# A change to a kernel

A Trainium2 kernel in raw Bass. Each change is traced through the code before it is run; then its result is given, and at the end why.

## The inputs

The reference program's inputs, by name, type and shape:

~~~text
L0_attn_x: float32 [8, 512, 128]
L0_attn_ln_g: float32 [128]
L0_attn_ln_b: float32 [128]
L0_attn_w_xproj: float32 [128, 192]
L0_attn_w_dt: float32 [64, 128]
L0_attn_b_dt: float32 [128]
L0_attn_A_log: float32 [128, 64]
L0_attn_D_ssm: float32 [128]
L0_attn_w_ssm_out: float32 [128, 128]
L0_attn_wq: float32 [128, 128]
L0_attn_wk: float32 [128, 32]
L0_attn_wv: float32 [128, 32]
L0_attn_wo: float32 [128, 128]
L0_attn_rel_bias: float32 [65, 16]
L0_attn_w_wm: float32 [128, 128]
L0_attn_b_wm: float32 [128]
L0_attn_episodic: float32 [1, 512, 16]
L0_attn_w_dc1: float32 [16, 64]
L0_attn_b_dc1: float32 [64]
L0_attn_w_dc2: float32 [64, 128]
L0_attn_b_dc2: float32 [128]
L0_attn_w_imp: float32 [128, 1]
L0_attn_b_imp: float32 [1]
L0_attn_w_conv: float32 [128, 4]
L0_attn_b_conv: float32 [128]
L0_ffn_kernel: float32 [128, 128]
L0_ffn_bias: float32 [128]
L0_ffn_a: float32 [128, 16]
L0_ffn_b: float32 [16, 128]
~~~

## The kernel

This version passes the check below. Parts that the changes do not touch are left out, as marked.

~~~python
from contextlib import ExitStack
import concourse.bass as bass
from concourse import mybir
F32 = mybir.dt.float32
BF16 = mybir.dt.bfloat16
ALU = mybir.AluOpType
ACT = mybir.ActivationFunctionType
AX = mybir.AxisListType
NB = 8
L = 512
D = 128
NT = L // 128
H, KVH, HD = 16, 4, 8
REP = H // KVH
W = 32
NBLK = L // W
HALO = W
LP = L + 2 * HALO
NS = 64
DTR = 64
SE = 512
CD = 16
TAPS = 4
RANK = 16
EPS = 1e-5
MASKED = -1.0e9
BIG = 3.0e38
UNITS = D // 2
PAIRS = UNITS // 2
GROUPS = UNITS // 4
RW_ATTN, RW_SSM, RW_CONV, RW_MEM, MEM_MIX = 0.2, 0.45, 0.15, 0.2, 0.3
ROUND = 12582912.0
RELPAD = 160
PRE = {n: i for i, n in enumerate(["xaT", "xnT", "dti", "dtpre", "B", "C", "q", "k", "v"])}
MEM = {n: i for i, n in enumerate(["es0", "conv", "es1", "pt0", "es2", "pt1", "es3", "pt2", "pt3"])}
TAIL = {n: i for i, n in enumerate(["proj", "back", "zT", "ffn"])}
N_PRE, N_MEM, N_TAIL = len(PRE), len(MEM), len(TAIL)
JOB_AT = {12: ("t", "back"), 14: ("p", "xaT"), 15: ("p", "xnT"), 17: ("t", "zT"), 18: ("t", "ffn"),
          22: ("p", "dti"), 23: ("p", "dtpre"), 27: ("p", "B"), 29: ("p", "C"), 31: ("m", "es0"),
          37: ("m", "conv"), 39: ("m", "es1"), 41: ("m", "pt0"), 44: ("m", "es2"), 47: ("m", "pt1"),
          48: ("m", "es3"), 51: ("p", "q"), 52: ("m", "pt2"), 55: ("m", "pt3"), 56: ("p", "k"),
          62: ("p", "v")}
EMPTY_LAG = 0
N_EARLY = 6
JOB_SLOT = {name: s for s, (_, name) in JOB_AT.items()}
AT = {
    "reduce": 3, "y_copy": 2, "project": 0, "proj_copy": 11, "residual": 13, "aggr2": 15, "root2": 13,
    "normalise2": 16, "output": 20,
    "ln_stats": 0, "ln_aggr": 2, "ln_root": 4, "ln_apply": 11, "scale_xn": 12, "softplus_exp": 23, "sum": 26,
    "softplus_logs": 25, "rounding": 27, "log1p": 25, "dt": 25, "u": 28, "high": 35, "r0": 36, "r1": 37,
    "mid": 41, "lo0": 41, "lo1": 43,
    "y_start": 5, "tanh": 37, "gate": 39,
}
SETUP_AT = 5
M_MAX_LAG, M_EXP_LAG, M_NORM_LAG = 1, 1, 4
SCORES_AT = {33 * k // 10: k for k in range(NBLK)}
BIAS_LAG, EXP_LAG, INV_LAG, NORM_LAG, PT_LAG, PT_COPY_LAG, PV_LAG, AO_COPY_LAG = 2, (3, 4), 6, 5, 10, 10, 12, 12
AHEAD = 2
def block_at(s, lag):
    return SCORES_AT.get(s - lag)
def memory_tile_at(s, lag):
    fam, name = JOB_AT.get(s - lag, ("", ""))
    return int(name[2]) if name[:2] == "es" else None
LN = {n: i + 1 for i, n in enumerate(
    ["stats", "aggr", "ve", "r", "vr", "vrr", "ve2", "r2", "xa", "xn"])}
N_LN = len(LN)
SP = {n: i + 1 for i, n in enumerate(
    ["abs", "relu", "exp", "sum", "ln", "lost", "log1p", "dt", "u", "hi0", "hi1", "r0", "r1", "mid0",
     "mid1", "lo0", "lo1"])}
N_SP = len(SP)
CV = {n: i + 1 for i, n in enumerate(["v", "tanh", "cs"])}
N_CV = len(CV)
L2 = {n: i + 1 for i, n in enumerate(["x1", "stats", "aggr", "ve", "r", "z"])}
N_L2 = len(L2)
N_PARTS_DMA = 24
N_PROJ = 3 + 4 + REP
N_Q_DMA = KVH * REP
N_V_DMA = 12
def hybrid_block_kernel(nc, x, ln_g, ln_b, w_xproj, w_dt, b_dt, A_log, D_ssm, w_ssm_out, wq, wk, wv,
                        wo, rel_bias, w_wm, b_wm, episodic, w_dc1, b_dc1, w_dc2, b_dc2, w_conv,
                        b_conv, ffn_w, ffn_bias, ffn_a, ffn_b, rel_dram, out):
    ctx = ExitStack()
    with ctx:
        def sb(name, shape, dt=F32):
            return ctx.enter_context(nc.sbuf_tensor(name, shape, dt))
        def sem(name):
            return ctx.enter_context(nc.semaphore(name))
        bank = [ctx.enter_context(nc.psum_tensor(f"bank{i}", [128, 512], F32)) for i in range(8)]
        dtP, uP, yP, sP, ptP, jobP = bank[0:2], bank[2:4], bank[4], bank[5], bank[6], bank[7]
        ident = sb("ident", [128, 128])
        sel_bc = sb("sel_bc", [96, GROUPS, 2, NS], BF16)
        sel_red = sb("sel_red", [128, GROUPS, 32])
        mhalf = sb("mhalf", [128, NT])
        eps_t = sb("eps_t", [128, NT])
        w_dti = sb("w_dti", [D, DTR])
# ... lines 96 to 112 left out
        alog2 = sb("alog2", [D, 2, NS])
        A_rep = sb("A_rep", [128, UNITS])
        epi = sb("epi", [128, 4, CD])
        w_dc1_s = sb("w_dc1_s", [CD, 64])
# ... lines 117 to 122 left out
        wf = sb("wf", [D, D])
        wf_abs = sb("wf_abs", [D, D])
        wmax = sb("wmax", [D, 1])
        wmax1 = sb("wmax1", [1, 1])
        ones_row = sb("ones_row", [1, 128])
        wsc = sb("wsc", [128, 4])
        W2 = sb("W2", [D, D])
        fa = sb("fa", [D, RANK])
        faT = sb("faT", [RANK, D])
        fb = sb("fb", [RANK, D])
        bias_row = sb("bias_row", [1, D])
        x_sb = sb("x_sb", [128, NB, NT, D])
        st = sb("st", [128, NT, 6])
        mv = sb("mv", [128, NT, 2])
        ve = sb("ve", [128, NT])
        rr = sb("rr", [128, NT])
        vr = sb("vr", [128, NT])
        rr2 = sb("rr2", [128, NT])
        xa = sb("xa", [128, NT, D])
        xn = sb("xn", [128, NT, D])
        xaT = [sb(f"xaT{p}", [D, LP]) for p in range(2)]
        xnT = sb("xnT", [D, L])
        B2 = [sb(f"B2_{p}", [128, L]) for p in range(2)]
        C2 = [sb(f"C2_{p}", [128, L]) for p in range(2)]
        sp_e, sp_r = (t[:, :, :].rearrange("p t d -> p (t d)") for t in (xn, xa))
        sp_l = sb("sp_l", [D, L])
        sp_t = sb("sp_t", [D, L])
        uv = sb("uv", [D, L])
        kn = uv[0:KVH * HD, :]
        dti, dtv, res = sp_l[0:DTR, :], sp_t, (sp_e, sp_r)
        parts = [sb(f"parts{i}", [D, 3, L], BF16) for i in range(2)]
        spread = [[sb(f"spread{i}_{p}", [96, 4, L], BF16) for p in range(2)] for i in range(2)]
        qn = sb("qn", [H * HD, L])
        v_tok = sb("v_tok", [128, NT, KVH, 32])
        q4 = sb("q4", [128, NBLK, REP, W])
        k4 = sb("k4", [128, KVH, LP])
        vw = sb("vw", [3 * W, NBLK, KVH, 32])
        dA = sb("dA", [128, 4, L])
        dbx = sb("dbx", [128, 3, L])
        hst = sb("hst", [128, 4, L])
        prod = sb("prod", [128, 8, L])
        yT = sb("yT", [D, L])
        s_sb = sb("s_sb", [128, 2, KVH, 3 * W])
        nmax = sb("nmax", [128, 2, KVH])
        prob = sb("prob", [128, 4, KVH, 3 * W])
        psum_r = sb("psum_r", [128, 4, KVH])
        pinv = sb("pinv", [128, 4, KVH])
        probT = sb("probT", [3 * W, KVH, 128])
        ao4 = sb("ao4", [128, REP, L])
        mmx = sb("mmx", [128, NT])
        msum = sb("msum", [128, NT])
        minv = sb("minv", [128, NT])
        mprob = sb("mprob", [128, 2, SE])
        mprobT = sb("mprobT", [128, 4, L])
        epiT, hidT, decT = mprobT[0:CD, 0, :], mprobT[0:64, 1, :], mprobT[:, 2, :]
        cv_v = sb("cv_v", [D, L])
        cv_a = sb("cv_a", [D, L])
        cs = sb("cs", [D, L])
        fT = sb("fT", [D, L])
        x1 = sb("x1", [128, NT, D])
        outb = sb("outb", [128, NT, D])
        st2 = sb("st2", [128, NT, 6])
        mv2 = sb("mv2", [128, NT, 2])
        vz = sb("vz", [128, NT])
        rz = sb("rz", [128, NT])
        zT, z = fT, outb
        x_in = [sem(f"x_in{i}") for i in range(2)]
        w_first, w_in = sem("w_first"), sem("w_in")
        a_in = sem("a_in")
        rel_out, bias_in = sem("rel_out"), sem("bias_in")
        bias_done = sem("bias_done")
        pool_zeros = sem("pool_zeros")
        w_scaled = sem("w_scaled")
        const_ready = sem("const_ready")
        init = sem("init")
        dt_ready, u_ready = sem("dt_ready"), sem("u_ready")
        exp_done, dbx_done, scan_done = sem("exp_done"), sem("dbx_done"), sem("scan_done")
        prod_done, red_done, y_started, y_evac = sem("prod_done"), sem("red_done"), sem("y_started"), sem("y_evac")
        s_ready, s_max = sem("s_ready"), sem("s_max")
# ... lines 202 to 205 left out
        ln_step, sp_step, cv_step, l2_step = sem("ln_step"), sem("sp_step"), sem("cv_step"), sem("l2_step")
        parts_in, k_in, v_in = sem("parts_in"), sem("k_in"), sem("v_in")
        q0_in, q_in = sem("q0_in"), sem("q_in")
        m_max, m_exp, m_inv, m_norm = sem("m_max"), sem("m_exp"), sem("m_inv"), sem("m_norm")
        out_ready, out_done = sem("out_ready"), sem("out_done")
        COUNT = {"p": N_PRE, "m": N_MEM, "t": N_TAIL}
        INDEX = {"p": PRE, "m": MEM, "t": TAIL}
        def wait(eng, s, value):
            if isinstance(value, int) and value <= 0:
                return
            eng.wait_ge(s, value)
        def job_count(fam, B, name):
            return B * COUNT[fam] + INDEX[fam][name] + 1
        def column(v):
            return v.rearrange("(p a) -> p a", a=1)
        def job_bank(front, name):
            return bank[4 + PRE[name] % 4] if front else jobP
        def wait_job(eng, fam, B, name):
            wait(eng, ready[fam], job_count(fam, B, name))
# ... lines 225 to 232 left out
        def first(B):
            return isinstance(B, int) and B == 0
        def last(B):
            return isinstance(B, int) and B == NB - 1
        INIT = {n: i + 1 for i, n in enumerate(
# ... lines 238 to 241 left out
        N_FIRST_DMA, N_W_DMA = 13, 18
# ... lines 243 to 250 left out
        def wait_heads(eng, B):
            if first(B):
                eng.wait_ge(q0_in, 16 * N_Q_DMA)
            else:
                wait(eng, q_in, B * 16 * N_Q_DMA)
        def softplus_step(eng, B, name):
            steps = {"log1p": (sp_l, sp_l, sp_t, ALU.subtract),
                     "dt": (dtv, sp_l, sp_r, ALU.add),
                     "u": (uv, dtv, xnT, ALU.mult)}
            o, a, b, op = steps[name]
            wait(eng, sp_step, B * N_SP + SP[name] - 1)
# ... lines 262 to 274 left out
        def _(sp):
            def x_load(b):
                sp.dma_start(x_sb[:, b, :, :], x[b].rearrange("(t p) d -> p t d", p=128)) \
                    .then_inc(x_in[min(b, 1)], 16)
# ... lines 279 to 303 left out
            def body(B, p):
                if not first(B):
                    store(B - 1, 1 - p)
                if not last(B):
                    front(B + 1, 1 - p)
            def load_weights():
# ... lines 310 to 326 left out
            def front(B, p):
                wait(sp, u_ready, (B - 1) * UNITS)
                wait(sp, dt_ready, (B - 1) * UNITS)
                for part, made in enumerate(("hi", "mid", "lo")):
                    for i in range(2):
                        wait(sp, sp_step, B * N_SP + SP[f"{made}{i}"])
                        for c in range(4):
                            sp.dma_start(spread[i][p][32 * part:32 * part + 32, c, :],
                                         parts[i][32 * c:32 * c + 32, part, :]).then_inc(parts_in, 16)
                if not first(B):
                    spread_heads(sp, B)
                wait(sp, done["p"], job_count("p", B, "k"))
                for g in range(KVH):
                    sp.dma_start(k4[32 * g:32 * g + HD, g, HALO:HALO + L], kn[g * HD:(g + 1) * HD, :]) \
                        .then_inc(k_in, 16)
                if first(B):
                    load_weights()
                wait(sp, done["p"], job_count("p", B, "v"))
                for j in range(3):
                    for m in range(4):
                        blocks = [n for n in range(NBLK) if 0 <= n - 1 + j < NBLK and (n - 1 + j) % 4 == m]
                        t0 = (blocks[0] - 1 + j) // 4
                        sp.dma_start(vw[32 * j:32 * j + 32, blocks[0]:blocks[-1] + 1:4, :, :]
                                     .rearrange("p n g h -> p n (g h)"),
                                     v_tok[32 * m:32 * m + 32, t0:t0 + len(blocks), :, :]
                                     .rearrange("p t g h -> p t (g h)")).then_inc(v_in, 16)
            def store(B, p):
                wait(sp, out_ready, B + 1)
                dst = out[B] if isinstance(B, int) else out[bass.ds(B, 1)].rearrange("a l d -> (a l) d")
                sp.dma_start(dst.rearrange("(t p) d -> p t d", p=128), outb[:, :, :]).then_inc(out_done, 16)
# ... lines 357 to 359 left out
        def _(act):
            act.wait_ge(init, INIT["A_t"])
            for j in range(2):
                ins = nc.scalar.activation(A_rep[64 * j:64 * j + 64, :],
                                           jobP[64 * j:64 * j + 64, 0:D].rearrange("p (g j) -> p g j", j=2)[:, :, j],
                                           ACT.Exp)
            ins.then_inc(init, 1)
            act.wait_ge(init, INIT["A_e"])
            nc.scalar.activation(A_rep[:, :], A_rep[:, :], ACT.Copy, scale=-1.0).then_inc(init, 1)
            act.wait_ge(init, INIT["rel_t"])
            act.wait_ge(const_ready, 1)
            nc.scalar.activation(relpad[:, W:W + 2 * W + 1], jobP[0:H, 0:2 * W + 1], ACT.Copy,
                                 scale=-1.0).then_inc(init, 1)
            def setup_step(s):
                if s == 0:
                    act.wait_ge(w_in, 16 * N_W_DMA)
                    act.wait_ge(init, INIT["epi_t"])
                    nc.scalar.activation(epiT, jobP[0:CD, :], ACT.Copy).then_inc(init, 1)
                if s == 1:
                    act.wait_ge(init, INIT["hid"])
                    nc.scalar.activation(hidT, jobP[0:64, :], ACT.Gelu, bias=bdc1_col[:, :]).then_inc(init, 1)
                if s == 2:
                    act.wait_ge(init, INIT["dec"])
                    nc.scalar.activation(decT, jobP[:, :], ACT.Identity, bias=bdc2_col).then_inc(init, 1)
                    act.wait_ge(init, INIT["dec_c"])
                    nc.scalar.activation(decTs[:, :], decT, ACT.Copy, scale=float(D) ** -0.5).then_inc(init, 1)
                if s == 3:
                    act.wait_ge(init, INIT["dec_t"])
                    nc.scalar.activation(dec_m[:, :, :].rearrange("p c d -> p (c d)"), jobP[:, :], ACT.Copy,
                                         scale=RW_MEM * MEM_MIX).then_inc(init, 1)
                    nc.scalar.activation(wf_abs[:, :], wf[:, :], ACT.Abs).then_inc(init, 1)
                if s == 5:
                    act.wait_ge(init, INIT["w_bc"])
                    nc.scalar.activation(wsc[:, 0:1], jobP[:, 0:1], ACT.Copy).then_inc(init, 1)
                if s == 6:
                    act.wait_ge(init, INIT["fa_t"])
                    nc.scalar.activation(faT[:, :], jobP[0:RANK, 0:D], ACT.Copy).then_inc(init, 1)
            def scale_xn(B):
                wait(act, ln_step, B * N_LN + LN["xa"])
                for t in range(NT):
                    ins = nc.scalar.activation(xn[:, t, :], xa[:, t, :], ACT.Copy, scale=rr2[:, t:t + 1])
                ins.then_inc(ln_step, 1)
            def pre_job(name, B, p, front=False):
                job = job_bank(front, name)
                wait_job(act, "p", B, name)
                if name == "xaT":
                    ins = nc.scalar.activation(xaT[p][:, HALO:HALO + L], job[:, :], ACT.Copy)
                elif name == "xnT":
                    ins = nc.scalar.activation(xnT[:, :], job[:, :], ACT.Identity, bias=b_col, scale=g_col)
                elif name == "dti":
                    ins = nc.scalar.activation(dti[:, :], job[0:DTR, :], ACT.Copy)
                elif name in "BC":
                    ins = nc.scalar.activation((B2 if name == "B" else C2)[p][:, :], job[:, :], ACT.Copy)
                elif name == "dtpre":
                    nc.scalar.activation(sp_e[:, :], job[:, :], ACT.Abs, bias=bdt_col).then_inc(sp_step, 1)
                    nc.scalar.activation(sp_r[:, :], job[:, :], ACT.Relu, bias=bdt_col).then_inc(sp_step, 1)
                    act.wait_ge(sp_step, B * N_SP + SP["relu"])
                    act.sem_inc(done["p"], 1)
                    return
                elif name == "k":
                    ins = nc.scalar.activation(kn, job[0:KVH * HD, :], ACT.Copy)
                elif name == "v":
                    wait(act, v_in, B * 16 * N_V_DMA)
                    ins = nc.scalar.activation(v_tok[:, :, :, 0:HD].rearrange("p t g h -> p (t g) h"),
                                               job[:, 0:128].rearrange("p (a h) -> p a h", h=HD), ACT.Copy)
                else:
                    if not first(B):
                        wait_heads(act, B - 1)
                    ins = nc.scalar.activation(qn[:, :], job[:, :], ACT.Copy, scale=-float(HD) ** -0.5)
                ins.then_inc(done["p"], 1)
            def softplus_exp(B):
                wait(act, sp_step, B * N_SP + SP["relu"])
                nc.scalar.activation(sp_e[:, :], sp_e[:, :], ACT.Exp, scale=-1.0).then_inc(sp_step, 1)
            def softplus_logs(B):
                wait(act, sp_step, B * N_SP + SP["sum"])
                nc.scalar.activation(sp_l[:, :], sp_e[:, :], ACT.Ln, bias=1.0).then_inc(sp_step, 1)
            def high_parts(B):
                wait(act, parts_in, B * 16 * N_PARTS_DMA)
                wait(act, sp_step, B * N_SP + SP["u"])
                for i, v in enumerate((dtv, uv)):
                    nc.scalar.activation(parts[i][:, 0, :], v[:, :], ACT.Copy).then_inc(sp_step, 1)
            def mid_parts(B):
                wait(act, sp_step, B * N_SP + SP["r1"])
                for i in range(2):
                    nc.scalar.activation(parts[i][:, 1, :], res[i][:, :], ACT.Copy).then_inc(sp_step, 1)
            def front(B, p):
                scale_xn(B)
                for name in PRE:
                    if name == "B":
                        softplus_exp(B)
                        softplus_logs(B)
                    if name == "q":
                        high_parts(B)
                    if name == "k":
                        mid_parts(B)
                    pre_job(name, B, p, front=True)
                for s in range(AHEAD):
                    unit_exp(B, s)
            def unit_exp(B, s):
                i, q = divmod(s, 4)
                wait(act, dt_ready, B * UNITS + s + 1)
                wait(act, scan_done, B * UNITS + s - 3)
                g = GROUPS * q + i
                nc.scalar.activation(dA[:, s % 4, :], dtP[s % 2][:, :], ACT.Exp, scale=A_rep[:, g:g + 1]) \
                    .then_inc(exp_done, 1)
            def y_copy(B):
                wait(act, red_done, (B + 1) * GROUPS)
                nc.scalar.activation(yT[:, :], yP[:, :], ACT.Copy).then_inc(y_evac, 1)
            def probabilities(B, k, half):
                if half == 0:
                    wait(act, s_max, B * NBLK + k + 1)
                    wait(act, pt_ready, B * NBLK + k - 3)
                for g in (2 * half, 2 * half + 1):
                    ins = nc.scalar.activation(prob[:, k % 4, g, :], s_sb[:, k % 2, g, :], ACT.Exp,
                                               bias=nmax[:, k % 2, g:g + 1], scale=-1.0,
                                               accum_out=psum_r[:, k % 4, g:g + 1])
                if half == 1:
                    ins.then_inc(p_exp, 1)
            def probT_copy(B, k):
                wait(act, pt_ready, B * NBLK + k + 1)
                wait(act, pv_ready, B * NBLK + k)
                nc.scalar.activation(probT[:, :, :].rearrange("p g t -> p (g t)"), ptP[0:3 * W, :], ACT.Copy) \
                    .then_inc(pt_evac, 1)
            def ao_copy(B, k):
                wait(act, pv_ready, B * NBLK + k + 1)
                if k == 0:
                    wait(act, ready["t"], B * N_TAIL - N_TAIL + 1)
                nc.scalar.activation(ao4[:, :, k * W:(k + 1) * W],
                                     ptP[:, 0:128].rearrange("p (r q) -> p r q", r=REP), ACT.Copy).then_inc(ao_evac, 1)
            def mem_exp(B, t):
                wait(act, m_max, B * NT + t + 1)
                if t >= 2:
                    wait_job(act, "m", B, f"pt{t - 2}")
                ins = nc.scalar.activation(mprob[:, t % 2, :], jobP[:, :], ACT.Exp, bias=mmx[:, t:t + 1],
                                           accum_out=msum[:, t:t + 1])
                ins.then_inc(m_exp, 1)
                act.wait_ge(m_exp, B * NT + t + 1)
                act.sem_inc(done["m"], 1)
            def memT_copy(B, t):
                wait_job(act, "m", B, f"pt{t}")
                if t == 0:
                    wait(act, ready["t"], B * N_TAIL - N_TAIL + 1)
                nc.scalar.activation(mprobT[:, :, t * 128:(t + 1) * 128],
                                     jobP[:, :].rearrange("p (c t) -> p c t", c=4), ACT.Copy).then_inc(done["m"], 1)
            def conv_bias(B):
                wait_job(act, "m", B, "conv")
                nc.scalar.activation(cv_v[:, :], jobP[:, :], ACT.Identity, bias=bconv_col).then_inc(cv_step, 1)
                act.wait_ge(cv_step, B * N_CV + CV["v"])
                act.sem_inc(done["m"], 1)
            def conv_tanh(B):
                nc.scalar.activation(cv_a[:, :], cv_v[:, :], ACT.Tanh, scale=0.5).then_inc(cv_step, 1)
            def proj_copy(B):
                wait_job(act, "t", B, "proj")
                nc.scalar.activation(fT[:, :], jobP[:, :], ACT.Identity, bias=bwm_s[:, :]).then_inc(done["t"], 1)
            def zT_copy(B):
                wait_job(act, "t", B, "zT")
                nc.scalar.activation(zT[:, :], jobP[:, :], ACT.Copy).then_inc(done["t"], 1)
            def empty_job(fam, name, B, p):
                if fam == "p":
                    if not last(B):
                        pre_job(name, B + 1, 1 - p)
                elif name == "zT":
                    if not first(B):
                        zT_copy(B - 1)
                elif name == "conv":
                    conv_bias(B)
                elif name[:2] == "pt":
                    memT_copy(B, int(name[2]))
            def body(B, p):
                for s in range(UNITS):
                    if s + AHEAD < UNITS:
                        unit_exp(B, s + AHEAD)
                    elif not last(B):
                        unit_exp(B + 1, s + AHEAD - UNITS)
                    if first(B):
                        setup_step(s - SETUP_AT)
                    else:
                        if s == AT["y_copy"]:
                            y_copy(B - 1)
                        if s == AT["proj_copy"]:
                            proj_copy(B - 1)
                    for half in range(2):
                        k = block_at(s, EXP_LAG[half])
                        if k is not None:
                            probabilities(B, k, half)
                    k = block_at(s, PT_COPY_LAG)
                    if k is not None:
                        probT_copy(B, k)
                    k = block_at(s, AO_COPY_LAG)
                    if k is not None:
                        ao_copy(B, k)
                    t = memory_tile_at(s, M_EXP_LAG)
                    if t is not None:
                        mem_exp(B, t)
                    if s - EMPTY_LAG in JOB_AT:
                        empty_job(*JOB_AT[s - EMPTY_LAG], B, p)
                    if s == AT["tanh"]:
                        conv_tanh(B)
                    if not last(B):
                        if s == AT["scale_xn"]:
                            scale_xn(B + 1)
                        if s == AT["softplus_exp"]:
                            softplus_exp(B + 1)
                        if s == AT["softplus_logs"]:
                            softplus_logs(B + 1)
                        if s == AT["high"]:
                            high_parts(B + 1)
                        if s == AT["mid"]:
                            mid_parts(B + 1)
            def tail(B, p):
                y_copy(B)
                proj_copy(B)
                zT_copy(B)
            run_batches(act, front, body, tail)
        @block.tensor
        def _(pe):
            mm = nc.tensor.matmul
            def transposes(srcs, rows, step, job=jobP):
                for c, src in enumerate(srcs):
                    ins = nc.tensor.transpose(job[0:rows, c * step:(c + 1) * step], src, ident[:, :])
                return ins
# ... lines 581 to 587 left out
            def setup_step(s):
                if s == 0:
                    pe.wait_ge(w_in, 16 * N_W_DMA)
                    wait(pe, done["p"], job_count("p", 0, "v"))
                    transposes([epi[:, c, :] for c in range(4)], CD, 128).then_inc(init, 1)
                if s == 1:
                    pe.wait_ge(init, INIT["epi_c"])
                    mm(jobP[0:64, :], w_dc1_s[:, :], epiT, start=True, stop=True).then_inc(init, 1)
                if s == 2:
                    pe.wait_ge(init, INIT["gelu"])
                    mm(jobP[:, :], w_dc2_s[:, :], hidT, start=True, stop=True).then_inc(init, 1)
                if s == 3:
                    pe.wait_ge(init, INIT["dec_s"])
                    transposes([decT[:, c * 128:(c + 1) * 128] for c in range(4)], 128, 128).then_inc(init, 1)
                if s == 4:
                    pe.wait_ge(init, INIT["w_max"])
                    nc.tensor.transpose(jobP[0:1, 0:D], wmax[:, :], ident[:, :]).then_inc(init, 1)
                if s == 5:
                    pe.wait_ge(init, INIT["w_max1"])
                    mm(jobP[:, 0:1], ones_row[:, :], wmax1[:, :], start=True, stop=True).then_inc(init, 1)
                if s == 6:
                    pe.wait_ge(init, INIT["w_q3"])
                    nc.tensor.transpose(jobP[0:RANK, 0:D], fa[:, :], ident[:, :]).then_inc(init, 1)
                if s == 7:
                    pe.wait_ge(init, INIT["fa_c"])
                    mm(jobP[:, 0:D], faT[:, :], fb[:, :], start=True, stop=True).then_inc(init, 1)
                if s == 8:
                    pe.wait_ge(init, INIT["W2"])
                    pe.wait_ge(w_scaled, 2)
            before = [None]
            def fill(fam, B, name):
                if before[0] is not None:
                    f, b, n = before[0]
                    wait(pe, done[f], job_count(f, b, n))
            def filled(ins, fam, B, name):
                ins.then_inc(ready[fam], 1)
                before[0] = (fam, B, name)
            def pre_job(name, B, p, front=False):
                job = job_bank(front, name)
                if not front:
                    fill("p", B, name)
                elif PRE[name] >= 4:
                    pe.wait_ge(done["p"], PRE[name] - 3)
                if name == "xaT":
                    wait(pe, ln_step, B * N_LN + LN["xa"])
                    ins = transposes([xa[:, t, :] for t in range(NT)], 128, 128, job)
                elif name == "xnT":
                    wait(pe, ln_step, B * N_LN + LN["xn"])
                    ins = transposes([xn[:, t, :] for t in range(NT)], 128, 128, job)
                elif name == "dti":
                    wait(pe, done["p"], job_count("p", B, "xnT"))
                    ins = mm(job[0:DTR, :], w_dti[:, :], xnT[:, :], start=True, stop=True)
                elif name == "dtpre":
                    wait(pe, done["p"], job_count("p", B, "dti"))
                    ins = mm(job[:, :], w_dt_s[:, :], dti[:, :], start=True, stop=True)
                elif name in "BC":
                    w = w_B2 if name == "B" else w_C2
                    ins = mm(job[:, :], w[:, :, :].rearrange("d j n -> d (j n)"), xnT[:, :], start=True, stop=True)
                elif name == "k":
                    ins = mm(job[0:KVH * HD, :], wk_s[:, :], xaT[p][:, HALO:HALO + L], start=True, stop=True)
                elif name == "v":
                    for t in range(NT):
                        ins = mm(job[:, t * 32:(t + 1) * 32], xaT[p][:, HALO + t * 128:HALO + (t + 1) * 128],
                                 wv_s[:, :], start=True, stop=True)
                else:
                    ins = mm(job[:, :], wq_s[:, :], xaT[p][:, HALO:HALO + L], start=True, stop=True)
                filled(ins, "p", B, name)
            def unit_u(B, p, s):
                i, q = divmod(s, 4)
                wait(pe, dbx_done, B * UNITS + s - 1)
                mm(uP[s % 2][:, :], sel_bc[:, i, :, :].rearrange("k j n -> k (j n)"), spread[1][p][:, q, :],
                   start=True, stop=True).then_inc(u_ready, 1)
            def unit_dt(B, p, s):
                i, q = divmod(s, 4)
                if s == 0:
                    wait(pe, parts_in, (B + 1) * 16 * N_PARTS_DMA)
                wait(pe, exp_done, B * UNITS + s - 1)
                mm(dtP[s % 2][:, :], sel_bc[:, i, :, :].rearrange("k j n -> k (j n)"), spread[0][p][:, q, :],
                   start=True, stop=True).then_inc(dt_ready, 1)
            def front(B, p):
                for name in PRE:
                    if name == "q":
                        pe.wait_ge(const_ready, 3)
                    pre_job(name, B, p, front=True)
                for s in range(AHEAD):
                    unit_dt(B, p, s)
                unit_u(B, p, 0)
            def y_start(B, p):
                if first(B):
                    pe.wait_ge(w_scaled, 1)
                wait(pe, y_evac, B)
                mm(yP[:, :], ddiag[:, :], xaT[p][:, HALO:HALO + L], start=True, stop=False,
                   skip_group_check=True).then_inc(y_started, 1)
            def reduce_group(B, i):
                wait(pe, prod_done, B * PAIRS + 2 * i + 2)
                for q in range(4):
                    ins = mm(yP[32 * q:32 * q + 32, :], sel_red[:, i, :], prod[:, (i % 2) * 4 + q, :], start=False,
                             stop=(i == GROUPS - 1), skip_group_check=True)
                ins.then_inc(red_done, 1)
            def scores(B, p, k):
                if k == 0:
                    wait(pe, k_in, (B + 1) * 16 * KVH)
                    wait_heads(pe, B)
                wait(pe, s_max, B * NBLK + k)
                mm(sP[:, 0:KVH * 3 * W], q4[:, k, :, :].rearrange("p r q -> p (r q)"), k4[:, :, k * W:k * W + 3 * W],
                   start=True, stop=True).then_inc(s_ready, 1)
            def prob_transposes(B, k):
                wait(pe, p_norm, B * NBLK + k + 1)
                wait(pe, ao_evac, B * NBLK + k)
                for g in range(KVH):
                    ins = nc.tensor.transpose(ptP[0:3 * W, g * 128:(g + 1) * 128], prob[:, k % 4, g, :], ident[:, :])
                ins.then_inc(pt_ready, 1)
            def values(B, p, k):
                if k == 0:
# ... lines 702 to 722 left out
                    ins = transposes([mprob[:, t % 2, c * 128:(c + 1) * 128] for c in range(4)], 128, 128)
                filled(ins, "m", B, name)
            def project(B, p, n):
                if n == 0:
                    fill("t", B, "proj")
                    ins = mm(jobP[:, :], w_x[:, :], xaT[p][:, HALO:HALO + L], start=True, stop=False)
                elif n == 1:
                    wait(pe, cv_step, (B + 1) * N_CV)
                    ins = mm(jobP[:, :], cs_id[:, :], cs[:, :], start=False, stop=False)
                elif n < 6:
                    wait(pe, done["m"], job_count("m", B, "pt3"))
                    ins = mm(jobP[:, :], dec_m[:, n - 2, :], mprobT[:, n - 2, :], start=False, stop=False)
                elif n < 10:
                    wait(pe, ao_evac, (B + 1) * NBLK)
                    ins = mm(jobP[:, :], wo_p[:, n - 6, :], ao4[:, n - 6, :], start=False, stop=False)
                else:
                    wait(pe, y_evac, B + 1)
                    ins = mm(jobP[:, :], w_ssm[:, :], yT[:, :], start=False, stop=True)
                    filled(ins, "t", B, "proj")
            def tail_job(name, B, p):
                fill("t", B, name)
                if name == "back":
                    wait(pe, done["t"], job_count("t", B, "proj"))
                    ins = transposes([fT[:, t * 128:(t + 1) * 128] for t in range(NT)], 128, 128)
                elif name == "zT":
                    wait(pe, l2_step, B * N_L2 + L2["z"])
                    ins = transposes([z[:, t, :] for t in range(NT)], 128, 128)
                else:
                    wait(pe, done["t"], job_count("t", B, "zT"))
                    for t in range(NT):
                        mm(jobP[:, t * D:(t + 1) * D], zT[:, t * 128:(t + 1) * 128], W2[:, :], start=True,
                           stop=False)
                        ins = mm(jobP[:, t * D:(t + 1) * D], ones_row[:, :], bias_row[:, :], start=False, stop=True)
                filled(ins, "t", B, name)
            def body(B, p):
                before[0] = ("p", B, "v")
                for s in range(UNITS):
                    if s + AHEAD < UNITS:
                        unit_dt(B, p, s + AHEAD)
                    elif not last(B):
                        unit_dt(B + 1, 1 - p, s + AHEAD - UNITS)
                    if s < UNITS - 1:
                        unit_u(B, p, s + 1)
                    elif not last(B):
                        unit_u(B + 1, 1 - p, 0)
                    if first(B):
                        setup_step(s - SETUP_AT)
                    else:
                        if s == AT["reduce"]:
                            reduce_group(B - 1, GROUPS - 1)
                        if 0 <= s - AT["project"] < N_PROJ:
                            project(B - 1, 1 - p, s - AT["project"])
                    if s == AT["y_start"]:
                        y_start(B, p)
                    if s >= AT["reduce"] + 4 and (s - AT["reduce"]) % 4 == 0:
                        reduce_group(B, (s - AT["reduce"]) // 4 - 1)
                    k = block_at(s, 0)
                    if k is not None:
                        scores(B, p, k)
                    k = block_at(s, PT_LAG)
                    if k is not None:
                        prob_transposes(B, k)
                    k = block_at(s, PV_LAG)
                    if k is not None:
                        values(B, p, k)
                    tap = s - JOB_SLOT["conv"] + TAPS - 1
                    if 0 <= tap < TAPS:
                        conv_tap(B, p, tap)
                    fam, name = JOB_AT.get(s, ("", ""))
                    if fam == "t" and not first(B):
                        tail_job(name, B - 1, 1 - p)
                    if fam == "p" and not last(B):
                        pre_job(name, B + 1, 1 - p)
                    if fam == "m" and name != "conv":
                        mem_job(name, B, p)
                    if last(B) and 0 < s - JOB_SLOT["pt3"] <= N_EARLY:
                        project(B, p, s - JOB_SLOT["pt3"] - 1)
            def tail(B, p):
                for n in range(N_EARLY, N_PROJ - 1):
                    project(B, p, n)
                reduce_group(B, GROUPS - 1)
                project(B, p, N_PROJ - 1)
# ... lines 805 to 808 left out
        def _(dve):
            v = nc.vector
            dve.sem_inc(out_done, 1)
            def skip_diagonal():
                dve.wait_ge(const_ready, 1)
                dve.wait_ge(w_first, 16 * N_FIRST_DMA)
                v.tensor_scalar(ddiag[:, :], ident[:, :], dssm_col, None, ALU.mult).then_inc(w_scaled, 1)
            def finish_bias():
                dve.wait_ge(bias_in, 16 * 3 * REP)
                v.memset(bias3[:, 0, :, 0:W], -MASKED)
                v.memset(bias3[:, 2, :, 2 * W:3 * W], -MASKED).then_inc(bias_done, 1)
                dve.wait_ge(bias_done, 1)
            def setup_step(s):
                if s == 1:
                    dve.wait_ge(w_in, 16 * N_W_DMA)
                    v.tensor_scalar(wo_p[:, :, :], wo_p[:, :, :], RW_ATTN, None, ALU.mult)
                    v.tensor_scalar(w_ssm[:, :], w_ssm[:, :], RW_SSM, None, ALU.mult)
                    v.scalar_tensor_tensor(w_x[:, :], w_x[:, :], RW_MEM, ident[:, :], ALU.mult, ALU.add)
                    v.tensor_scalar(cs_id[:, :], ident[:, :], 0.5 * RW_CONV, None, ALU.mult)
                    v.tensor_scalar(bwm_s[:, :], bwm_col, RW_MEM, None, ALU.mult)
                    for k in range(TAPS):
                        ins = v.tensor_scalar(convdiag[:, k, :], ident[:, :], wconv_s[:, k:k + 1], None, ALU.mult)
                    ins.then_inc(w_scaled, 1)
                if s == 3:
                    dve.wait_ge(init, INIT["w_abs"])
                    v.tensor_reduce(wmax[:, :], wf_abs[:, :], AX.X, ALU.max).then_inc(init, 1)
                if s == 4:
                    dve.wait_ge(init, INIT["w_maxt"])
                    v.tensor_reduce(wmax1[:, :], jobP[0:1, 0:D], AX.X, ALU.max).then_inc(init, 1)
                if s == 5:
                    dve.wait_ge(init, INIT["w_c"])
                    v.reciprocal(wsc[:, 3:4], wsc[:, 0:1]).then_inc(init, 1)
                    dve.wait_ge(init, INIT["w_r"])
                    v.tensor_scalar(wsc[:, 1:2], wsc[:, 3:4], 7.0, None, ALU.mult)
                    v.tensor_scalar(wsc[:, 2:3], wsc[:, 0:1], 1.0 / 7.0, None, ALU.mult).then_inc(init, 1)
                    dve.wait_ge(init, INIT["w_s"])
                    v.tensor_scalar(wf_abs[:, :], wf[:, :], wsc[:, 1:2], ROUND, ALU.mult, ALU.add).then_inc(init, 1)
                    dve.wait_ge(init, INIT["w_q1"])
                    v.tensor_scalar(wf_abs[:, :], wf_abs[:, :], ROUND, 7.0, ALU.subtract, ALU.min).then_inc(init, 1)
                    dve.wait_ge(init, INIT["w_q2"])
                    v.tensor_scalar(wf_abs[:, :], wf_abs[:, :], -8.0, wsc[:, 2:3], ALU.max, ALU.mult).then_inc(init, 1)
                if s == 7:
                    dve.wait_ge(init, INIT["ab"])
                    v.tensor_tensor(W2[:, :], wf_abs[:, :], jobP[:, 0:D], ALU.add).then_inc(init, 1)
# ... lines 853 to 859 left out
            def ln_stats_there(B):
                dve.wait_ge(ln_step, B * N_LN + LN["stats"])
            def ln_aggr(B):
                for t in range(NT):
                    ins = v.bn_aggr(mv[:, t, :], st[:, t, :])
                ins.then_inc(ln_step, 1)
                dve.wait_ge(ln_step, B * N_LN + LN["aggr"])
                v.tensor_scalar(ve[:, :], mv[:, :, 1], EPS, None, ALU.add).then_inc(ln_step, 1)
            def xin(B):
                if isinstance(B, int):
                    return x_sb[:, B, :, :]
                return x_sb[:, bass.ds(B, 1), :, :].rearrange("p a t d -> p (a t) d")
            def ln_apply(B):
                dve.wait_ge(ln_step, B * N_LN + LN["r2"])
                for t in range(NT):
                    ins = v.tensor_scalar(xa[:, t, :], xin(B)[:, t, :], mv[:, t, 0:1], rr[:, t:t + 1], ALU.subtract,
                                          ALU.mult)
                ins.then_inc(ln_step, 1)
            def softplus_sum(B):
                dve.wait_ge(sp_step, B * N_SP + SP["exp"])
                v.tensor_scalar(sp_t[:, :], sp_e[:, :], 1.0, None, ALU.add).then_inc(sp_step, 1)
            def softplus_rounding(B):
                dve.wait_ge(sp_step, B * N_SP + SP["ln"])
                v.scalar_tensor_tensor(sp_t[:, :], sp_t[:, :], 1.0, sp_e[:, :], ALU.subtract, ALU.subtract) \
                    .then_inc(sp_step, 1)
            def front(B, p):
                ln_stats(B)
                ln_stats_there(B)
                ln_aggr(B)
                ln_apply(B)
                skip_diagonal()
                softplus_sum(B)
                softplus_rounding(B)
                for name in ("log1p", "dt", "u"):
                    softplus_step(v, B, name)
                for name in ("r0", "r1", "lo0", "lo1"):
                    part_step(v, B, name)
                finish_bias()
            def unit_input(B, p, s):
                if s == 0:
                    wait(dve, done["p"], job_count("p", B, "C"))
                wait(dve, u_ready, B * UNITS + s + 1)
                wait(dve, scan_done, B * UNITS + (s - 2 if s else 0))
                v.tensor_tensor(dbx[:, s % 3, :], uP[s % 2][:, :], B2[p][:, :], ALU.mult).then_inc(dbx_done, 1)
            def unit_scan(B, s):
                wait(dve, exp_done, B * UNITS + s + 1)
                wait(dve, dbx_done, B * UNITS + s + 1)
                wait(dve, prod_done, B * PAIRS + s // 2 - 1)
                v.tensor_tensor_scan(hst[:, s % 4, :], dA[:, s % 4, :], dbx[:, s % 3, :], 0.0, ALU.mult,
                                     ALU.add).then_inc(scan_done, 1)
            def scores_there(B, k):
                wait(dve, s_ready, B * NBLK + k + 1)
                wait(dve, p_exp, B * NBLK + k - 1)
            def bias_and_max(B, k):
                row = 0 if k == 0 else 2 if k == NBLK - 1 else 1
                for g in range(KVH):
                    ins = v.tensor_tensor_reduce(s_sb[:, k % 2, g, :], sP[:, g * 3 * W:(g + 1) * 3 * W],
                                                 bias3[:, row, g, :], 1.0, BIG, ALU.add, ALU.min,
                                                 nmax[:, k % 2, g:g + 1])
                ins.then_inc(s_max, 1)
            def inverse_sums(B, k):
                wait(dve, p_exp, B * NBLK + k + 1)
                wait(dve, p_norm, B * NBLK + k - 3)
                v.reciprocal(pinv[:, k % 4, :], psum_r[:, k % 4, :]).then_inc(p_inv, 1)
            def mem_max(B, t):
                wait_job(dve, "m", B, f"es{t}")
                v.tensor_reduce(mmx[:, t:t + 1], jobP[:, :], AX.X, ALU.max, negate=True).then_inc(m_max, 1)
            def mem_norm(B, t):
                wait(dve, m_exp, B * NT + t + 1)
                v.reciprocal(minv[:, t:t + 1], msum[:, t:t + 1]).then_inc(m_inv, 1)
                dve.wait_ge(m_inv, B * NT + t + 1)
                v.tensor_scalar(mprob[:, t % 2, :], mprob[:, t % 2, :], minv[:, t:t + 1], None, ALU.mult) \
                    .then_inc(m_norm, 1)
            def conv_gate(B):
                wait(dve, cv_step, B * N_CV + CV["tanh"])
                wait(dve, ready["t"], B * N_TAIL - N_TAIL + 1)
                v.scalar_tensor_tensor(cs[:, :], cv_a[:, :], 1.0, cv_v[:, :], ALU.add, ALU.mult).then_inc(cv_step, 1)
            def residual(B):
                wait_job(dve, "t", B, "back")
                v.tensor_tensor(x1[:, :, :], jobP[:, :].rearrange("p (t d) -> p t d", t=NT), xin(B), ALU.add) \
                    .then_inc(l2_step, 1)
                dve.wait_ge(l2_step, B * N_L2 + L2["x1"])
                dve.sem_inc(done["t"], 1)
                for t in range(NT):
                    ins = v.bn_stats(st2[:, t, :], x1[:, t, :])
                ins.then_inc(l2_step, 1)
            def stats2_there(B):
                dve.wait_ge(l2_step, B * N_L2 + L2["stats"])
            def aggr2(B):
                for t in range(NT):
                    ins = v.bn_aggr(mv2[:, t, :], st2[:, t, :])
                ins.then_inc(l2_step, 1)
                dve.wait_ge(l2_step, B * N_L2 + L2["aggr"])
                v.tensor_scalar(vz[:, :], mv2[:, :, 1], EPS, None, ALU.add).then_inc(l2_step, 1)
            def normalise2(B):
                wait(dve, l2_step, B * N_L2 + L2["r"])
                wait(dve, out_done, B * 16 + 1)
                for t in range(NT):
                    ins = v.tensor_scalar(z[:, t, :], x1[:, t, :], mv2[:, t, 0:1], rz[:, t:t + 1], ALU.subtract,
                                          ALU.mult)
                ins.then_inc(l2_step, 1)
            def output(B):
# ... lines 962 to 966 left out
            def body(B, p):
                for s in range(UNITS):
                    if s == AT["ln_aggr"] and not last(B):
                        ln_stats_there(B + 1)
                    k = block_at(s, BIAS_LAG)
                    if k is not None:
                        scores_there(B, k)
                    if s == AT["aggr2"] and not first(B):
                        stats2_there(B - 1)
                    unit_input(B, p, s)
                    if s >= 1:
                        unit_scan(B, s - 1)
                    if first(B):
                        setup_step(s - SETUP_AT)
                    k = block_at(s, BIAS_LAG)
                    if k is not None:
                        bias_and_max(B, k)
                    k = block_at(s, INV_LAG)
                    if k is not None:
                        inverse_sums(B, k)
                    t = memory_tile_at(s, M_MAX_LAG)
                    if t is not None:
                        mem_max(B, t)
                    t = memory_tile_at(s, M_NORM_LAG)
                    if t is not None:
                        mem_norm(B, t)
                    if s == AT["gate"]:
                        conv_gate(B)
                    if not first(B):
                        if s == AT["residual"]:
                            residual(B - 1)
                        if s == AT["aggr2"]:
                            aggr2(B - 1)
                        if s == AT["normalise2"]:
                            normalise2(B - 1)
                        if s == AT["output"]:
                            output(B - 1)
                    if not last(B):
                        if s == AT["ln_stats"]:
                            ln_stats(B + 1)
                        if s == AT["ln_aggr"]:
                            ln_aggr(B + 1)
                        if s == AT["ln_apply"]:
                            ln_apply(B + 1)
                        if s == AT["sum"]:
                            softplus_sum(B + 1)
                        if s == AT["rounding"]:
                            softplus_rounding(B + 1)
                unit_scan(B, UNITS - 1)
            def tail(B, p):
                residual(B)
                stats2_there(B)
                aggr2(B)
                normalise2(B)
                output(B)
            run_batches(dve, front, body, tail)
        @block.gpsimd
        def _(pool):
# ... lines 1025 to 1062 left out
            def ln_root_step(B, n):
                o, a, b, op = ((rr, ve[:, :], mhalf, ALU.pow), (vr, mv[:, :, 1], rr, ALU.mult),
                               (vr, vr[:, :], rr, ALU.mult), (vr, vr[:, :], eps_t, ALU.add),
                               (rr2, vr[:, :], mhalf, ALU.pow))[n]
                wait(pool, ln_step, B * N_LN + LN["ve"] + n)
                g.tensor_tensor(o[:, :], a, b[:, :], op).then_inc(ln_step, 1)
            def front(B, p):
                for n in range(5):
                    ln_root_step(B, n)
                other_constants()
                spread_heads(pool, B)
            def pair_product(B, p, m):
                wait(pool, scan_done, B * UNITS + 2 * m + 2)
                if m % 2 == 0:
                    wait(pool, red_done, B * GROUPS + m // 2 - 1)
                g.tensor_tensor(prod[:, 2 * (m % 4):2 * (m % 4) + 2, :], hst[:, 2 * (m % 2):2 * (m % 2) + 2, :],
                                C2[p][:, :].unsqueeze(1).to_broadcast([128, 2, L]), ALU.mult).then_inc(prod_done, 1)
            def prob_norm(B, k):
                wait(pool, p_inv, B * NBLK + k + 1)
                g.tensor_tensor(prob[:, k % 4, :, :], prob[:, k % 4, :, :],
                                pinv[:, k % 4, :].unsqueeze(2).to_broadcast([128, KVH, 3 * W]), ALU.mult) \
                    .then_inc(p_norm, 1)
            def root2(B):
                wait(pool, l2_step, B * N_L2 + L2["ve"])
                g.tensor_tensor(rz[:, :], vz[:, :], mhalf[:, :], ALU.pow).then_inc(l2_step, 1)
            def body(B, p):
                for s in range(UNITS):
                    if s % 2 == 1:
                        pair_product(B, p, s // 2)
                    k = block_at(s, NORM_LAG)
                    if k is not None:
                        prob_norm(B, k)
                    if not first(B):
                        if s == AT["root2"]:
                            root2(B - 1)
                    if not last(B):
                        if 0 <= s - AT["ln_root"] < 5:
                            ln_root_step(B + 1, s - AT["ln_root"])
                        for name in ("log1p", "dt", "u"):
                            if s == AT[name]:
                                softplus_step(g, B + 1, name)
                        for name in ("r0", "r1", "lo0", "lo1"):
                            if s == AT[name]:
                                part_step(g, B + 1, name)
            def tail(B, p):
                root2(B)
            run_batches(pool, front, body, tail)
_INS = ["L0_attn_x", "L0_attn_ln_g", "L0_attn_ln_b", "L0_attn_w_xproj", "L0_attn_w_dt", "L0_attn_b_dt",
# ... lines 1111 to 1114 left out
def kernel(**inputs):
# ... lines 1116 to 1121 left out
    for name in _INS:
        a = _np.ascontiguousarray(inputs[name])
        arrays[f"in_{name}_dram"] = a
        args.append(nc.dram_tensor(f"in_{name}_dram", a.shape, _mybir.dt.from_np(a.dtype), kind="ExternalInput").ap())
    rel_dram = nc.dram_tensor("rel_table", [H, W, RELPAD], F32, kind="Internal").ap()
    out = nc.dram_tensor("out_0_dram", (NB, L, D), F32, kind="ExternalOutput").ap()
# ... lines 1128 to 1131 left out
~~~

## The check

Each version is built for the chip and then run in the instruction-level simulator with its race detector on. The run must end, and the outputs must be finite and agree with the reference within bounds. A version can fail by a data race, a semaphore race, a deadlock, NaN or inf, wrong values, a read of memory that it has not written, or a refusal by the build. The simulator fills memory that was never written with NaN and refuses most reads of bytes that still belong to an earlier tile.

## Change 1, to the kernel above

~~~diff
--- before.py
+++ after.py
@@ -55,7 +55,7 @@
 M_MAX_LAG, M_EXP_LAG, M_NORM_LAG = 1, 1, 4
 SCORES_AT = {33 * k // 10: k for k in range(NBLK)}
 BIAS_LAG, EXP_LAG, INV_LAG, NORM_LAG, PT_LAG, PT_COPY_LAG, PV_LAG, AO_COPY_LAG = 2, (3, 4), 6, 5, 10, 10, 12, 12
-AHEAD = 2
+AHEAD = 1
 def block_at(s, lag):
     return SCORES_AT.get(s - lag)
 def memory_tile_at(s, lag):
@@ -157,7 +157,6 @@
         q4 = sb("q4", [128, NBLK, REP, W])
         k4 = sb("k4", [128, KVH, LP])
         vw = sb("vw", [3 * W, NBLK, KVH, 32])
-        dA = sb("dA", [128, 4, L])
         dbx = sb("dbx", [128, 3, L])
         hst = sb("hst", [128, 4, L])
         prod = sb("prod", [128, 8, L])
@@ -458,9 +457,8 @@
             def unit_exp(B, s):
                 i, q = divmod(s, 4)
                 wait(act, dt_ready, B * UNITS + s + 1)
-                wait(act, scan_done, B * UNITS + s - 3)
                 g = GROUPS * q + i
-                nc.scalar.activation(dA[:, s % 4, :], dtP[s % 2][:, :], ACT.Exp, scale=A_rep[:, g:g + 1]) \
+                nc.scalar.activation(dtP[s % 2][:, :], dtP[s % 2][:, :], ACT.Exp, scale=A_rep[:, g:g + 1]) \
                     .then_inc(exp_done, 1)
             def y_copy(B):
                 wait(act, red_done, (B + 1) * GROUPS)
@@ -654,6 +652,8 @@
                 filled(ins, "p", B, name)
             def unit_u(B, p, s):
                 i, q = divmod(s, 4)
+                if s == 0:
+                    wait(pe, parts_in, (B + 1) * 16 * N_PARTS_DMA)
                 wait(pe, dbx_done, B * UNITS + s - 1)
                 mm(uP[s % 2][:, :], sel_bc[:, i, :, :].rearrange("k j n -> k (j n)"), spread[1][p][:, q, :],
                    start=True, stop=True).then_inc(u_ready, 1)
@@ -661,7 +661,7 @@
                 i, q = divmod(s, 4)
                 if s == 0:
                     wait(pe, parts_in, (B + 1) * 16 * N_PARTS_DMA)
-                wait(pe, exp_done, B * UNITS + s - 1)
+                wait(pe, scan_done, B * UNITS + s - 1)
                 mm(dtP[s % 2][:, :], sel_bc[:, i, :, :].rearrange("k j n -> k (j n)"), spread[0][p][:, q, :],
                    start=True, stop=True).then_inc(dt_ready, 1)
             def front(B, p):
@@ -757,14 +757,14 @@
             def body(B, p):
                 before[0] = ("p", B, "v")
                 for s in range(UNITS):
+                    if s < UNITS - 1:
+                        unit_u(B, p, s + 1)
+                    elif not last(B):
+                        unit_u(B + 1, 1 - p, 0)
                     if s + AHEAD < UNITS:
                         unit_dt(B, p, s + AHEAD)
                     elif not last(B):
                         unit_dt(B + 1, 1 - p, s + AHEAD - UNITS)
-                    if s < UNITS - 1:
-                        unit_u(B, p, s + 1)
-                    elif not last(B):
-                        unit_u(B + 1, 1 - p, 0)
                     if first(B):
                         setup_step(s - SETUP_AT)
                     else:
@@ -905,7 +905,7 @@
                 wait(dve, exp_done, B * UNITS + s + 1)
                 wait(dve, dbx_done, B * UNITS + s + 1)
                 wait(dve, prod_done, B * PAIRS + s // 2 - 1)
-                v.tensor_tensor_scan(hst[:, s % 4, :], dA[:, s % 4, :], dbx[:, s % 3, :], 0.0, ALU.mult,
+                v.tensor_tensor_scan(hst[:, s % 4, :], dtP[s % 2][:, :], dbx[:, s % 3, :], 0.0, ALU.mult,
                                      ALU.add).then_inc(scan_done, 1)
             def scores_there(B, k):
                 wait(dve, s_ready, B * NBLK + k + 1)
~~~

### Trace

1. The hunks, in order.
- `AHEAD` goes 2 to 1, moving `unit_dt` (PE) and `unit_exp` (ACT).
- SBUF tensor `dA` is removed.
- `unit_exp` drops its `scan_done` wait and writes `dtP[s % 2]` in place (banks 0 and 1).
- `unit_u` gains a `parts_in` wait at s == 0.
- `unit_dt` waits on `scan_done` B*64+s-1 instead of `exp_done`.
- PE body issues `unit_u` before `unit_dt`.
- `unit_scan` reads `dtP[s % 2]`.

2. Are all units still produced? The front makes dt(0), u(0), exp(0). Body s makes u(s+1), dt(s+1), exp(s+1); s=63 makes unit 0 of B+1 except in the last batch. Counts stay 64 per batch.

3. Can PE overwrite bank s%2 too early? dt(0) and dt(1) of batch 0 have values -1 and 0, so they skip the wait, and the banks have no earlier unit. dt(2) waits for 1, so scan(0) has read bank 0. dt(30) waits for B*64+29, so scan(28) is complete. dt(B+1,0) waits for B*64+63, scan(62), on bank 0; dt(B+1,1) waits for (B+1)*64, scan(63), on bank 1. The count is exact each time, and scan(s-2) itself waited for exp(s-2).

4. Does the in-place exp race? exp(s) waits `dt_ready` s+1; scan(s) waits `exp_done` s+1; dt(s+2) waits scan(s). Each increment is attached to the engine instruction, which the Trainium skill's PSUM page gives as a completion signal. While ACT writes bank s%2, DVE may read the other bank and PE may write only that other one after scan(s-1). `uP` is banks 2 and 3; front jobs are banks 4 to 7. No same-bank meeting of two engines remains.

5. Operand legality: ScalarE reads and writes PSUM as fp32. The scan has one PSUM tensor input, `dtP`, and one SBUF input, `dbx`; the PSUM page permits at most one. Its output `hst` is SBUF. `[128, 512]` fp32 is one bank. Exp values stay fp32.

6. Does the removed ACT wait order anything else? It told ACT that scan(s-4) was done. `dt_ready` s+1 now carries scan(s-2), which is newer. PE formerly learnt exp(s) in body s, issued in ACT body s-2; now it learns exp(s-1), also issued in ACT body s-2. The ACT work known to be behind it is the same.

7. Is `spread[1]` read before its DMAs land? In body 63, u(B+1,0) precedes dt(B+1,0), but the added wait asks (B+2)*384, all 24 DMAs per batch through B+1. In the front, dt(0) waits first. `sp.front` waits on both `u_ready` and `dt_ready` before reuse, so swapping the two matmuls leaves reuse covered.

8. Steady-state deadlock? PE body s waits scan(s-1), issued in DVE body s. That needs u(s) from PE body s-1, exp(s-1) from ACT body s-2, and pairs through pool body about s-3. No cycle at s=1, 30 or 63.

9. Places where an engine waits on a later body:
- `y_copy` at ACT 2 needs reduce at PE 3. PE 3 first issues dt(4), needing scan(2) and so exp(2), issued in ACT 1. exp(3) also precedes `y_copy` in ACT 2. It closes.
- `softplus_logs` at ACT 25 needs the sum at DVE 26. DVE 26 does scan(25), needing exp(25) from ACT 24, and u(26) from PE 25. PE 25 needs scan(24). It closes.
- Pool 25 `log1p` needs rounding at DVE 27; scan(26) needs exp(26), first in ACT 25, and pairs through 11, before pool 25.
- Pool 13 `root2` needs DVE 15; scan(14) needs pair 5, pool 11.

10. Setup: DVE body 8 waits `w_abs` from ACT 8, behind exp(9), dt(9), scan(7). `unit_scan` stands before `setup_step` in DVE's body, so scan(7) is already issued. DVE body 10 waits `w_c` from ACT 10, behind scan(9), likewise earlier. DVE body 12 waits for PE 12, behind scan(11), earlier too.

11. Tile jobs: `mem_max` at 32 needs PE 31; `residual` at 13 needs PE 12, which needs ACT 11; `output` at 20 needs PE 18. None points to a later PE or ACT body. `prob_transposes` k=5 at PE 26 needs ao_copy 4, in ACT 25 ahead of `softplus_logs`.

12. Every printed use of `dA` is replaced. The partly omitted `run_batches`, `other_constants` and `part_step` cannot be checked for `dA` or loop shape. Space only shrinks by 8 KiB per partition.

13. The riskiest access is PE refilling `dtP[s % 2]` after the in-place exp and PSUM scan; `wait(pe, scan_done, B * UNITS + s - 1)` closes it. The riskiest progress point, `y_copy` at ACT 2, closes because exp(2) is issued first. The forecast is a pass.

Verdict before the run: it passes the check (chance of passing: 90 in 100).

### Result

The version passed the check. It also gave the right result on a Trainium2 chip.

## Why change 1 passed

A near version failed with a data race:

~~~text
RaceCondition: Single-core race (core 0)
READ(spread1_1) without proper synchronization with prior op WRITE(spread1_1) that updates parts_in to 464, but this READ only waited on parts_in >= 384. The prior op is SDMA packets on HWDGE queue of SP (qSPDynamicHW) engines 0,1,2,3,4,5,6,7,8,9,10,11,12,13,14,15 (#99 on engine 0).
Prior Instruction I-164 :  SP DMACopy wait:S[sp_step]>=28 out=[dt.bfloat16@spread1_1_set:[[2048, 32], [1, 512]]] in=[dt.bfloat16@parts1_set:[[1536, 32], [1, 512]]] queue=qSPDynamicHW mode=Copy oob_is_err=True cce_op=AluOpType.bypass single_packet=False ant_dge_precooked=False  update:S[parts_in]+=16
[cut]
~~~

From that version to this one:

~~~diff
--- before.py
+++ after.py
@@ -653,4 +653,6 @@
             def unit_u(B, p, s):
                 i, q = divmod(s, 4)
+                if s == 0:
+                    wait(pe, parts_in, (B + 1) * 16 * N_PARTS_DMA)
                 wait(pe, dbx_done, B * UNITS + s - 1)
                 mm(uP[s % 2][:, :], sel_bc[:, i, :, :].rearrange("k j n -> k (j n)"), spread[1][p][:, q, :],
~~~

The weakest place is the last trip of the PE body. There `unit_u(B + 1, 1 - p, 0)` now stands before `unit_dt(B + 1, 1 - p, ...)`, whose `parts_in` wait used to cover both reads.

The near version lacks the wait in `unit_u`. Its message fits unit 0 of batch 1. That read of `spread1_1` had waited only for 384 = 24 * 16, batch 0's DMAs. The write takes `parts_in` to 464 = 384 + 5 * 16, the fifth DMA of batch 1: part hi, i = 1, c = 0. Its wait `sp_step` >= 28 = 17 + 11 is `hi1`.

Here `wait(pe, parts_in, (B + 1) * 16 * N_PARTS_DMA)`, called with batch 1, asks for 768, so all 24 DMAs have landed. The message shows the missing order. That only a full completion count means landed data is stated in the Trainium skill's DMA page. The near version on a chip: not run.

The in-place banks hold through `wait(pe, scan_done, B * UNITS + s - 1)`. Unit s-2 was the last user of bank s%2, and its scan is complete before PE refills it. The scan has one PSUM tensor input, `dtP`, within the PSUM page's limit.

The trace in hindsight. The forecast was right. Step 7 decided it: it found the u-before-dt order at body 63 and recounted the new wait as (B+2)*384, which is 768 for B = 0.

Step 8 is false in a detail: "pairs through pool body about s-3". scan(s-1) waits for (s-1)//2 - 1 pairs, so the last needed pair is in pool body s-4 for odd s and s-5 for even s. The true bodies are earlier, so its conclusion stands.

Step 12 rested on left-out lines for `dA` and for the loop shape of `run_batches`. The pass settles that the build and simulator accept them, and the chip run gave the right result.

To carry over. When two reads of DMA-filled buffers on one engine are reordered and only the formerly first one carries the completion wait, check that the new first read waits for the full count itself, above all where one batch hands over to the next.
